# A change to a kernel

A Trainium2 kernel in raw Bass for eight cores. Each change is traced through the code before it is run; then its result is given, and at the end why.

## The inputs

From the reference program:

~~~python
kernel_name = 'mk_prb_d1_jaxref_1024_3732dc'
def setup_inputs(seed: int = 0):
    np.random.seed(seed)
    _w = jnp.asarray
    def _L0_attn_setup():
        import jax, jax.numpy as jnp
        import numpy as np
        B, T, D, H = (4, 2048, 1024, 16)
        HD = D // H
        def l2_norm(x, eps=1e-12):
            return x / jnp.maximum(jnp.linalg.norm(x, axis=-1, keepdims=True), eps)
        key = jax.random.key(seed)
        ks = jax.random.split(key, 11)
        std = 0.02
        w = lambda k, shape: jax.random.normal(k, shape, jnp.float32) * std
        return dict(x=jax.random.normal(ks[0], (B, T, D), jnp.float32), Wq=w(ks[1], (D, D)), Wk=w(ks[2], (D, D)), Wv=w(ks[3], (D, D)), Wgamma=w(ks[4], (D, H)), Wf1=w(ks[5], (D, HD)), Wf2=w(ks[6], (HD, D)), Wog1=w(ks[7], (D, HD)), Wog2=w(ks[8], (HD, D)), norm_w=jnp.ones((D,), jnp.float32), Wo=w(ks[9], (D, D)))
    _L0_attn_in = _L0_attn_setup()
    def _L0_ffn_setup():
        import jax, jax.numpy as jnp
        import numpy as np
        D_IN, D_HID = (1024, 4096)
        def _ternary(key, shape):
            return jax.random.randint(key, shape, -1, 2).astype(jnp.float32)
        def _tlin(x, w, s):
            return jnp.einsum('bsi,oi->bso', x, w) * s
        key = jax.random.key(seed)
        ks = jax.random.split(key, 12)
        inv = lambda fan: 1.0 / np.sqrt(fan).astype(np.float32)
        return {'x': jax.random.normal(ks[0], (4, 2048, D_IN), dtype=jnp.float32), 'w1_w': _ternary(ks[1], (D_HID, D_IN)), 'w1_s': jax.random.uniform(ks[2], (D_HID,), dtype=jnp.float32) * inv(D_IN), 'w2_w': _ternary(ks[3], (D_HID, D_IN)), 'w2_s': jax.random.uniform(ks[4], (D_HID,), dtype=jnp.float32) * inv(D_IN), 'h1_w': _ternary(ks[5], (D_HID, D_HID)), 'h1_s': jax.random.uniform(ks[6], (D_HID,), dtype=jnp.float32) * inv(D_HID), 'h2_w': _ternary(ks[7], (D_HID, D_HID)), 'h2_s': jax.random.uniform(ks[8], (D_HID,), dtype=jnp.float32) * inv(D_HID), 'w3_w': _ternary(ks[9], (D_IN, D_HID)), 'w3_s': jax.random.uniform(ks[10], (D_IN,), dtype=jnp.float32) * inv(D_HID)}
    _L0_ffn_in = _L0_ffn_setup()
    _d = {
        "L0_attn_x": _L0_attn_in["x"],
        "L0_attn_Wq": _L0_attn_in["Wq"],
        "L0_attn_Wk": _L0_attn_in["Wk"],
        "L0_attn_Wv": _L0_attn_in["Wv"],
        "L0_attn_Wgamma": _L0_attn_in["Wgamma"],
        "L0_attn_Wf1": _L0_attn_in["Wf1"],
        "L0_attn_Wf2": _L0_attn_in["Wf2"],
        "L0_attn_Wog1": _L0_attn_in["Wog1"],
        "L0_attn_Wog2": _L0_attn_in["Wog2"],
        "L0_attn_norm_w": _L0_attn_in["norm_w"],
        "L0_attn_Wo": _L0_attn_in["Wo"],
        "L0_ffn_w1_w": _L0_ffn_in["w1_w"],
        "L0_ffn_w1_s": _L0_ffn_in["w1_s"],
        "L0_ffn_w2_w": _L0_ffn_in["w2_w"],
        "L0_ffn_w2_s": _L0_ffn_in["w2_s"],
        "L0_ffn_h1_w": _L0_ffn_in["h1_w"],
        "L0_ffn_h1_s": _L0_ffn_in["h1_s"],
        "L0_ffn_h2_w": _L0_ffn_in["h2_w"],
        "L0_ffn_h2_s": _L0_ffn_in["h2_s"],
        "L0_ffn_w3_w": _L0_ffn_in["w3_w"],
        "L0_ffn_w3_s": _L0_ffn_in["w3_s"],
    }
    _x0 = _d["L0_attn_x"]
    _d["L0_attn_x"] = jax.random.normal(jax.random.fold_in(jax.random.key(seed), 1), (8, 4096, 1024), dtype=_x0.dtype)
    del _x0
    return _d
~~~

## The kernel

This version passes the check below. Parts that the changes do not touch are left out, as marked.

~~~python
import numpy as np
import ml_dtypes
import concourse.bass as bass
import concourse.mybir as mybir
from concourse.bass_utils import run_bass_kernel_spmd
from contextlib import ExitStack
BF16 = mybir.dt.bfloat16
F32 = mybir.dt.float32
AF = mybir.ActivationFunctionType
ALU = mybir.AluOpType
AX = mybir.AxisListType
BND = ml_dtypes.bfloat16
T, D, NH, HD, CH = 4096, 1024, 16, 64, 64
BT = 1024
NB = T // BT
NT = T // 128
SBK = 16
def _tile_ocp(w):
    din, dout = w.shape
    dc, oc = din // 128, dout // 128
    return np.ascontiguousarray(
        w.reshape(dc, 128, oc, 128).transpose(2, 1, 0, 3).reshape(oc, 128, dc * 128))
def host_prepare(inputs):
    g = lambda n: np.ascontiguousarray(np.asarray(inputs[n], dtype=np.float32))
    cm = {}
# ... lines 26 to 32 left out
    for nm, k in (("s1", "L0_ffn_w1_s"), ("s2", "L0_ffn_w2_s"),
                  ("sh1", "L0_ffn_h1_s"), ("sh2", "L0_ffn_h2_s"),
                  ("s3", "L0_ffn_w3_s")):
        cm[nm] = np.ascontiguousarray(g(k).reshape(-1, 128).T)
    by_half = np.arange(1024).reshape(8, 2, 64).transpose(1, 0, 2).reshape(-1)
    for nm, k in (("wq", "L0_attn_Wq"), ("wk", "L0_attn_Wk")):
        cm[nm] = np.ascontiguousarray(g(k).reshape(8, 128, 1024))
# ... lines 40 to 47 left out
    cm["actc"] = np.tile(np.array([[1e-5, 1.0, 4e-5, 0.0]], np.float32), (128, 1))
# ... lines 49 to 51 left out
        np.concatenate([np.concatenate([su, iu], 1)] * 2, 0)).astype(BND)
    lc = np.zeros((128, 128), np.float32)
    lc[0:64, 0:64] = iu
    lc[64:128, 64:128] = iu
    cm["lcum"] = lc.astype(BND)
    cm["ident"] = np.eye(128).astype(BND)
    sel = np.zeros((128, 2), np.float32)
    sel[63, 0] = sel[127, 1] = 1.0
    cm["sel"] = sel.astype(BND)
    cm["lcum2"] = (lc + np.eye(128, dtype=np.float32)).astype(BND)
    xs = [np.ascontiguousarray(np.asarray(inputs["L0_attn_x"][b], np.float32)) for b in range(8)]
    return cm, xs
def declare_io(nc):
    d = {}
    def di(name, shape, dtype, kind="ExternalInput"):
        d[name] = nc.dram_tensor(name, list(shape), dtype, kind=kind).ap()
    di("x", (T, D), F32)
    di("xT", (D, T), F32)
    for nm in ("wq", "wk", "wv"):
        di(nm, (8, 128, 1024), F32)
    di("wgam", (128, 128), F32)
    di("f1og1", (128, 1024), F32)
    di("f2og2", (128, 1024), F32)
    di("w12", (16, 128, 4096), F32)
    di("h1t", (32, 128, 4096), F32)
    di("h2t", (32, 128, 4096), F32)
    di("w3t", (8, 128, 4096), F32)
    di("wot", (8, 128, 1024), F32)
    for nm, n in (("s1", 32), ("s2", 32), ("sh1", 32), ("sh2", 32), ("s3", 8), ("nw", 8)):
        di(nm, (128, n), F32)
    di("actc", (128, 4), F32)
    di("mask", (128, 128), BF16)
    di("lcum", (128, 128), BF16)
    di("ident", (128, 128), BF16)
    di("sel", (128, 2), BF16)
    di("lcum2", (128, 128), BF16)
    di("y", (8, 128, T), F32, kind="ExternalOutput")
    for nm in ("hd1", "hd2", "hd3"):
        di(nm, (32, 128, T), BF16, kind="Internal")
    di("pd", (64, 2, 64, 8, 64), BF16, kind="Internal")
    for nm in ("nd", "ed"):
        di(nm, (64, 16, 64, 64), BF16, kind="Internal")
    di("fmd", (NT, 128, 2048), BF16, kind="Internal")
    di("vd", (64, 2, 64, 512), BF16, kind="Internal")
    di("kd", (64, 2, 64, 512), BF16, kind="Internal")
    di("ond", (8, 128, T), BF16, kind="Internal")
    return d
def unit_places():
    pre, place, tail = list(range(16)), {}, []
    n = 16
    for tk in range(NT):
        b = tk // 8
        cnt = ((1, 1, 0, 1, 1, 1, 1), (1, 1, 1, 1, 1, 1, 2), (1, 1, 1, 1, 1, 1, 2), (1, 1, 0, 1, 1, 1, 1))[b]
        for k in range(7):
            place[tk, k] = list(range(n, n + cnt[k]))
            n += cnt[k]
    tail = list(range(n, 256))
    return pre, place, tail
def build_program():
    nc = bass.Bass("TRN2", target_bir_lowering=False)
    io = declare_io(nc)
    stack = ExitStack()
    PRE, PLACE, TAIL = unit_places()
    def unit_ot(nu):
        u = nu % 64
        return (u // 2, u % 2) if nu >= 4 else (u % 2, u // 2)
    def sem(name):
        return stack.enter_context(nc.semaphore("s_" + name))
    def sem2(name):
        return [sem(name + "0"), sem(name + "1")]
    def sem3(name):
        return [sem(name + "0"), sem(name + "1"), sem(name + "2")]
    def sem4(name):
        return [sem(name + "%d" % i) for i in range(4)]
    def sb(name, shape, dtype, st):
        return st.enter_context(nc.sbuf_tensor(name, shape, dtype))
    with stack:
        lcum = sb("c_lcum", [128, 128], BF16, stack)
        lcum2 = sb("c_lcum2", [128, 128], BF16, stack)
        mask = sb("c_mask", [128, 128], BF16, stack)
        ident = sb("c_ident", [128, 128], BF16, stack)
        sel = sb("c_sel", [128, 2], BF16, stack)
        actc = sb("c_actc", [128, 4], F32, stack)
        s1c = sb("c_s1", [128, 32], F32, stack)
        s2c = sb("c_s2", [128, 32], F32, stack)
        sh1c = sb("c_sh1", [128, 32], F32, stack)
        sh2c = sb("c_sh2", [128, 32], F32, stack)
        s3c = sb("c_s3", [128, 8], F32, stack)
        nwc = sb("c_nw", [128, 8], F32, stack)
# ... lines 141 to 146 left out
        dn01 = stack.enter_context(nc.psum_tensor("dn01", [128, 1024], F32))
        b23 = stack.enter_context(nc.psum_tensor("b23", [128, 1024], F32))
        b45 = stack.enter_context(nc.psum_tensor("b45", [128, 1024], F32))
        b67 = stack.enter_context(nc.psum_tensor("b67", [128, 1024], F32))
# ... lines 151 to 155 left out
            gkb = sb("gkb", [128, 1024], BF16, st)
            em = sb("em", [128, 1024], BF16, st)
            ep = sb("ep", [128, 1024], BF16, st)
            ea = sb("ea", [128, 1024], BF16, st)
            za = sb("za", [128, 1024], F32, st)
# ... lines 161 to 180 left out
        HB = [sb("HB%d" % i, [128, 32 * BT], BF16, stack) for i in range(2)]
        with ExitStack() as st:
            E = sb("E", [128, 4096], F32, st)
            N = sb("N", [128, 4096], BF16, st)
# ... lines 185 to 208 left out
        E_STORES = 8 * SBK
        s_const, s_pw, s_wqkv = sem("const"), sem("pw"), sem3("wqkv")
        s_wl = sem3("wl")
        s_xl, s_bn, s_mv, s_lnr, s_rs, s_xnm, s_xT = (
            sem2("xl"), sem("bn"), sem("mv"), sem("lnr"), sem("rs"), sem("xnm"), sem("xt"))
        s_id, s_xp, s_actc = sem("id"), [sem("xp%d" % i) for i in range(6)], sem("actc")
        s_z, s_zc, s_q, s_qa, s_k, s_ka, s_ksq = (
            sem("z"), sem("zc"), sem("q"), sem("qa"), sem("k"), sem("ka"), sem("ksq"))
        s_ss, s_ssm, s_rl, s_rn, s_kn = sem("ss"), sem("ssm"), sem("rl"), sem("rn"), sem("kn")
        s_gm, s_ga, s_gp, s_v, s_vc, s_vs = (
            sem("gm"), sem("ga"), sem("gp"), sem("v"), sem("vc"), sem2("vs"))
        s_gk, s_abs, s_ez, s_ln1, s_mn, s_gkb = (
            sem("gk"), sem("abs"), sem("ez"), sem("ln1"), sem("mn"), sem("gkb"))
        s_c1, s_c2, s_ep, s_em, s_ea = sem("c1"), sem("c2"), sem("ep"), sem("em"), sem("ea")
        s_kb, s_eg, s_ab, s_pk = sem("kb"), sem("eg"), sem("ab"), sem("pk")
        s_xe, s_pT, s_fk, s_fa, s_fq = sem("xe"), sem("pT"), sem("fk"), sem("fa"), sem("fq")
        s_dm, s_dc, s_ks, s_fs = sem("dm"), sem("dc"), sem2("ks"), sem2("fs")
        s_oT, s_oe = sem("oT"), sem("oe")
        s_ap, s_ape, s_ns = sem("ap"), sem("ape"), sem("ns")
        s_l1a, s_l1b, s_l1t, s_l1h = sem("l1a"), sem("l1b"), sem("l1t"), sem("l1h")
        s_hs, s_hl, s_hm, s_hg = sem2("hs"), sem2("hl"), sem("hm"), sem("hg")
        s_nl, s_inv, s_e16, s_es = sem("nl"), sem("inv"), sem("e16"), sem("es")
        s_rr, s_bi = sem2("rr"), sem("bi")
# ... lines 232 to 239 left out
        def chunk_place(h):
            c, pos = h // 7, h % 7
            return (c, pos) if c < 64 else (None, pos)
        def pe_unit(e, nu, both=True):
            b, u = nu // 64, nu % 64
            oc, ts = unit_ot(nu)
            slot, bk = nu // 4, nu % 2
            r = ring[slot % 3]
            w = (oc % 2) * 2048
            if nu % 4 == 0:
                e.wait_ge(s_wl[slot % 3], SBK * (slot // 3 + 1))
            if nu == 0:
                e.wait_ge(s_xe, 4)
            if nu == 2 or (u == 0 and b):
                e.wait_ge(s_xe, 8 * (b + 1))
            if nu >= 2:
                e.wait_ge(s_l1t, nu - 1)
            for dc in range(8):
                mm = e.matmul(dn01[:, bk * 512:bk * 512 + 512], r[:, w + dc * 128:w + dc * 128 + 128],
                              xn[b % 2][:, dc, ts * 512:ts * 512 + 512], start=(dc == 0), stop=(dc == 7))
            mm.then_inc(s_l1a, 1)
            if not both:
                return
            pe_unit_b(e, nu)
        def pe_unit_b(e, nu):
            b, u = nu // 64, nu % 64
            oc, ts = unit_ot(nu)
            bk = nu % 2
            r = ring[nu // 4 % 3]
            if nu >= 2:
                e.wait_ge(s_l1h, nu - 1)
            w = (oc % 2) * 2048 + 1024
            for dc in range(8):
                mm = e.matmul(b23[:, bk * 512:bk * 512 + 512], r[:, w + dc * 128:w + dc * 128 + 128],
                              xn[b % 2][:, dc, ts * 512:ts * 512 + 512], start=(dc == 0), stop=(dc == 7))
            mm.then_inc(s_l1b, 1)
        def pe_proj(e, tk, kind):
            b, c0 = tk // 8, (tk % 8) * 128
            for hf in range(2):
                for dc in range(8):
                    mm = e.matmul(b45[:, hf * 512:hf * 512 + 512], xn[b % 2][:, dc, c0:c0 + 128],
                                  wqkv[:, kind, dc, hf * 512:hf * 512 + 512], start=(dc == 0), stop=(dc == 7))
            return mm
        def pe_xnt(e, j):
            P = b45 if j >= 8 or j % 2 == 0 else b67
            e.wait_ge(s_xnm, j + 1)
            if 2 <= j < 8:
                e.wait_ge(s_xe, j - 1)
            for dc in range(8):
                mm = e.matmul(P[:, dc * 128:dc * 128 + 128], xnt_of(j)[:, dc * 128:dc * 128 + 128], ident[:],
                              start=True, stop=True)
            mm.then_inc(s_xT, 1)
        def pe_pack(e, tk, kind):
            if kind == 0:
# ... lines 294 to 300 left out
            for p in range(8):
                m = kind * 1024 + p * 128
                mm = e.matmul(b67[:, p * 128:p * 128 + 128], pack[tk % 2][:, m:m + 128], ident[:],
                              start=True, stop=True)
            mm.then_inc(s_pT, 1)
        def pe_dec(e, tk):
            e.wait_ge(s_ep, tk + 1)
            for p in range(8):
                mm = e.matmul(b67[:, 528 + 2 * p:530 + 2 * p], ep[:, p * 128:p * 128 + 128], sel[:],
                              start=True, stop=True, skip_group_check=True)
            mm.then_inc(s_dm, 1)
        def pe_ap(e, tk, half):
            F = fm[tk % 2]
            for pl in range(4):
                p = half * 4 + pl
                for hp in range(2):
                    r0 = hp * 64
                    o0 = hp * 512 + pl * 128
                    for c in range(2):
                        mm = e.matmul(b67[c * 64:c * 64 + 64, o0:o0 + 128], F[r0:r0 + 64, p, c * 64:c * 64 + 64],
                                      F[r0:r0 + 64, 8 + p:24:8, c * 64:c * 64 + 64],
                                      start=True, stop=True, tile_position=(r0, c * 64), skip_group_check=True)
            mm.then_inc(s_ap, 1)
        def tensor_p1(e):
            e.wait_ge(s_id, SBK)
            for j in range(4):
                pe_xnt(e, j)
            for nu in PRE[0:2]:
                pe_unit(e, nu)
            for j in range(4, 8):
                pe_xnt(e, j)
            for nu in PRE[2:]:
                pe_unit(e, nu)
            e.wait_ge(s_const, 10 * SBK)
            for tk in range(NT):
                b, c0 = tk // 8, (tk % 8) * 128
                if tk % 8 == 0:
                    e.wait_ge(s_xe, 8 * (b + 1))
                if tk:
                    e.wait_ge(s_ep, tk)
                    e.wait_ge(s_em, tk)
                else:
                    e.wait_ge(s_wqkv[0], 8 * SBK)
                pe_proj(e, tk, 0).then_inc(s_q, 1)
                if tk:
                    e.wait_ge(s_ea, tk)
                if tk % 4 == 0:
                    if tk == 0:
                        e.wait_ge(s_pw, 3 * SBK)
                    for dc in range(8):
                        mm = e.matmul(b67[:, 0:512], f1og1[:, dc * 128:dc * 128 + 128],
                                      xn[b % 2][:, dc, c0:c0 + 512], start=(dc == 0), stop=(dc == 7))
                    mm.then_inc(s_z, 1)
                for dc in range(8):
                    mm = e.matmul(b67[:, 512:528], xn[b % 2][:, dc, c0:c0 + 128], wgam[:, dc * 16:dc * 16 + 16],
# ... lines 356 to 361 left out
                if tk:
                    e.wait_ge(s_zc, tk // 4 + 1)
                    e.wait_ge(s_ga, tk + 1)
                    e.wait_ge(s_dc, tk)
                    pe_pack(e, tk - 1, 0)
# ... lines 367 to 401 left out
                if tk:
                    e.wait_ge(s_ape, 2 * tk - 1)
                    pe_ap(e, tk - 1, 1)
                for nu in PLACE[tk, 5]:
                    pe_unit(e, nu)
                e.wait_ge(s_gkb, tk + 1)
                if tk + 8 < NT:
                    e.wait_ge(s_xe, tk + 9)
                for hf in range(2):
                    mm = e.matmul(b45[:, hf * 512:hf * 512 + 512], lcum[:], gkb[:, hf * 512:hf * 512 + 512],
                                  start=True, stop=True)
                mm.then_inc(s_c1, 1)
                if tk:
                    e.wait_ge(s_ape, 2 * tk)
                else:
                    e.wait_ge(s_ga, 1)
                for hf in range(2):
                    mm = e.matmul(b67[:, hf * 512:hf * 512 + 512], lcum2[:], gkb[:, hf * 512:hf * 512 + 512],
                                  start=True, stop=True)
                mm.then_inc(s_c2, 1)
                for nu in PLACE[tk, 6]:
                    pe_unit(e, nu)
            for k, nu in enumerate(TAIL):
                pe_unit(e, nu)
                if k == 1:
                    e.wait_ge(s_ea, NT)
                    pe_dec(e, NT - 1)
                if k == 2:
                    e.wait_ge(s_dc, NT)
# ... lines 431 to 438 left out
                if k == 6:
                    e.wait_ge(s_ape, 2 * NT - 1)
                    pe_ap(e, NT - 1, 1)
        def pe_half_group(e, Gd, half):
# ... lines 443 to 460 left out
        def tensor_p2(e):
            for Gd in range(256):
                pe_half_group(e, Gd, 0)
                pe_half_group(e, Gd, 1)
# ... lines 465 to 524 left out
        def pe_ot(e, tk, hf):
            if hf == 0:
                e.wait_ge(s_on, tk + 1)
            if tk or hf:
                e.wait_ge(s_oe, 2 * tk + hf)
            for i in range(4):
                m = hf * 512 + i * 128
                mm = e.matmul(b67[:, 512 + i * 128:640 + i * 128], gt[tk % 2][:, m:m + 128], ident[:],
                              start=True, stop=True, skip_group_check=True)
            mm.then_inc(s_oT, 1)
        def turn_place(h):
            t, q = h // 14 - 1, h % 14
            return (t, q - 4) if 0 <= t < NT and q in (4, 5) else (None, None)
        def tensor_p3(e):
            for h in range(512):
                pe_half_group(e, 256 + h // 2, h % 2)
                c, pos = chunk_place(h)
                if c is not None:
                    pe_chain(e, c, pos)
                tk, hf = turn_place(h)
                if tk is not None:
                    pe_ot(e, tk, hf)
# ... lines 547 to 579 left out
        def xb_of(j):
            return xb[j % 2] if j >= 6 else (xb[0], xb[1], za, mn, ksq, kn)[j]
        def xnt_of(j):
            return xnt[j % 2] if j >= 6 else (xnt[0], xnt[1], em, ep, ea, gkb)[j]
        def dve_ln_stats(e, j):
            x = xb_of(j)
            if j < 8:
                e.wait_ge(s_xp[j % 6], SBK * (j // 6 + 1))
            else:
                e.wait_ge(s_xl[j % 2], SBK * (j // 2 - 3))
            if j:
                e.wait_ge(s_mv, j)
            e.bn_stats(st6[:, 0:6], x[:, 0:512]).then_inc(s_bn, 1)
            e.bn_stats(st6[:, 6:12], x[:, 512:1024]).then_inc(s_bn, 1)
            e.wait_ge(s_bn, 2 * (j + 1))
            if j >= 2:
                e.wait_ge(s_xnm, j - 1)
            e.bn_aggr(mv[:, (j % 2) * 2:(j % 2) * 2 + 2], st6[:]).then_inc(s_mv, 1)
        def dve_ln_norm(e, j):
            e.wait_ge(s_rs, j + 1)
            e.wait_ge(s_mv, j + 1)
            if j >= 6:
                e.wait_ge(s_xT, j - 5 if j < 8 else j - 1)
            e.tensor_scalar(xnt_of(j)[:], xb_of(j)[:], mv[:, (j % 2) * 2:(j % 2) * 2 + 1],
                            rst[:, j % 2:j % 2 + 1], op0=ALU.subtract, op1=ALU.mult).then_inc(s_xnm, 1)
        def dve_unit(e, nu):
            oc, ts = unit_ot(nu)
            bk, O = nu % 2, (nu // 64) * 32 + oc
            e.wait_ge(s_l1b, nu + 1)
            e.wait_ge(s_l1t, nu + 1)
            if ts == 0 and O >= 2:
                e.wait_ge(s_hs[O % 2], SBK * (O // 2))
            e.scalar_tensor_tensor(hst[O % 2][:, ts * 512:ts * 512 + 512], b23[:, bk * 512:bk * 512 + 512],
                                   s2c[:, oc:oc + 1], tsl[bk][:], op0=ALU.mult, op1=ALU.mult).then_inc(s_l1h, 1)
        def dve_ape(e, tk, half):
            n = 2 * tk + half
            e.wait_ge(s_ap, n + 1)
            if half == 0 and tk:
                e.wait_ge(s_ns, 12 * SBK * tk)
            e.tensor_tensor(npt[:, half].rearrange("p a h t -> p h a t"),
                            b67[:].rearrange("p (h a t) -> p h a t", h=8, a=2),
                            mask[:].rearrange("p (a t) -> p a t", a=2).unsqueeze(1).broadcast_to((128, 8, 2, 64)),
                            op=ALU.mult).then_inc(s_ape, 1)
        def dve_fm(e, tk, kind):
            pb = tk % 2
            e.wait_ge(s_pT, 3 * tk + kind + 1)
            if kind == 2 and tk >= 2:
                e.wait_ge(s_fs[pb], SBK * (tk // 2))
            e.tensor_copy(fm[pb][:, kind * 8:kind * 8 + 8, :].rearrange("p a b -> p (a b)"),
                          b67[:]).then_inc(s_fk if kind == 0 else s_fq, 1)
        def vector_p1(e):
            for j in range(9):
                if j < 8:
                    dve_ln_stats(e, j)
                if j:
                    dve_ln_norm(e, j - 1)
            e.wait_ge(s_const, 10 * SBK)
            for nu in PRE[0:2]:
                dve_unit(e, nu)
            dve_ln_stats(e, 8)
            dve_ln_norm(e, 8)
            for nu in PRE[2:]:
                dve_unit(e, nu)
            for tk in range(NT):
                pb, j = tk % 2, tk + 9
                if j < NT:
# ... lines 646 to 648 left out
                if tk:
                    dve_fm(e, tk - 1, 0)
                e.wait_ge(s_ksq, tk + 1)
                if tk:
                    e.wait_ge(s_rl, tk)
                e.reduce_sum(ss[:], h16(ksq[:]), axis=AX.X).then_inc(s_ss, 1)
                e.wait_ge(s_ss, tk + 1)
                e.tensor_scalar(ss[:], ss[:], 1e-24, None, op0=ALU.max).then_inc(s_ssm, 1)
                if PLACE[tk, 2]:
                    for nu in PLACE[tk, 1]:
                        dve_unit(e, nu)
                e.wait_ge(s_ga, tk + 1)
                if tk:
                    e.wait_ge(s_eg, tk)
                e.tensor_scalar(gp[:], tg[:], -0.5, -0.5, op0=ALU.mult, op1=ALU.add).then_inc(s_gp, 1)
                e.wait_ge(s_v, tk + 1)
                if tk >= 2:
                    e.wait_ge(s_vs[pb], 2 * SBK * (tk // 2))
                e.tensor_copy(vb[pb][:], b45[:]).then_inc(s_vc, 1)
                for nu in PLACE[tk, 2] or PLACE[tk, 1]:
                    dve_unit(e, nu)
                if tk:
                    dve_fm(e, tk - 1, 2)
                e.wait_ge(s_abs, tk + 1)
                if tk:
                    e.wait_ge(s_gkb, tk)
                e.tensor_scalar(mn[:], b45[:], 0.0, None, op0=ALU.min).then_inc(s_mn, 1)
                if tk:
                    dve_ape(e, tk - 1, 0)
                e.wait_ge(s_mn, tk + 1)
                e.wait_ge(s_ln1, tk + 1)
                if tk:
                    e.wait_ge(s_c2, tk)
                e.tensor_tensor(gkb[:], mn[:], za[:], op=ALU.subtract).then_inc(s_gkb, 1)
                e.wait_ge(s_rn, tk + 1)
                e.wait_ge(s_ka, tk + 1)
                if tk:
                    e.wait_ge(s_ab, tk)
                e.tensor_tensor(h16(kn[:]), h16(kb[pb][:]), rn[:].unsqueeze(-1).broadcast_to((128, 16, 64)),
                                op=ALU.mult).then_inc(s_kn, 1)
                if j < NT:
                    dve_ln_norm(e, j)
                for nu in PLACE[tk, 3] + PLACE[tk, 4]:
                    dve_unit(e, nu)
                if tk:
                    dve_ape(e, tk - 1, 1)
                for nu in PLACE[tk, 5]:
                    dve_unit(e, nu)
                e.wait_ge(s_em, tk + 1)
                e.wait_ge(s_kn, tk + 1)
                if tk >= 2:
                    e.wait_ge(s_pT, 3 * (tk - 1))
                    e.wait_ge(s_ks[pb], 2 * SBK * (tk // 2))
                e.tensor_tensor(pack[pb][:, 0:1024], kn[:], em[:], op=ALU.mult).then_inc(s_kb, 1)
                e.wait_ge(s_kb, tk + 1)
                e.tensor_copy(kt[pb][:].rearrange("p (h a b) -> p a h b", h=2, a=8),
                              pack[pb][:, 0:1024].rearrange("p (a h b) -> p a h b", h=2, a=8)).then_inc(s_kt, 1)
                e.wait_ge(s_ea, tk + 1)
                e.wait_ge(s_gp, tk + 1)
                e.tensor_tensor(h16(ea[:]), h16(ea[:]), gp[:].unsqueeze(-1).broadcast_to((128, 16, 64)),
                                op=ALU.mult).then_inc(s_eg, 1)
                e.wait_ge(s_ep, tk + 1)
                e.wait_ge(s_qa, tk + 1)
                e.tensor_tensor(pack[pb][:, 2048:3072], qb[pb][:], ep[:], op=ALU.mult).then_inc(s_pk, 1)
                e.wait_ge(s_eg, tk + 1)
                e.tensor_tensor(pack[pb][:, 1024:2048], kn[:], ea[:], op=ALU.mult).then_inc(s_ab, 1)
                for nu in PLACE[tk, 6]:
                    dve_unit(e, nu)
# ... lines 717 to 770 left out
        def dve_gstat(e, tk):
            g = gt[tk % 2]
            e.wait_ge(s_gm2[tk % 2], 4 * SBK * (tk // 2 + 1))
            if tk:
                e.wait_ge(s_gv, tk)
            e.bn_stats(gst[:, 0:6], g[:, 0:512]).then_inc(s_gb, 1)
            e.bn_stats(gst[:, 6:12], g[:, 512:1024]).then_inc(s_gb, 1)
            e.wait_ge(s_gb, 2 * (tk + 1))
            if tk:
                e.wait_ge(s_on, tk)
            e.bn_aggr(gmv[:], gst[:]).then_inc(s_gv, 1)
        def dve_oln(e, tk):
            g = gt[tk % 2]
            e.wait_ge(s_gr, tk + 1)
            e.wait_ge(s_gv, tk + 1)
            e.tensor_scalar(g[:], g[:], gmv[:, 0:1], grs[:, 0:1],
                            op0=ALU.subtract, op1=ALU.mult).then_inc(s_on, 1)
        def vector_p3(e):
            e.wait_ge(s_es, E_STORES)
            e.memset(Sst[:], 0.0).then_inc(s_bi, 1)
            e.wait_ge(s_bi, 1)
            for h in range(452):
                c, pos = chunk_place(h)
                if c is not None:
                    dve_chain(e, c, pos)
                if h == 450:
                    dve_gstat(e, NT - 1)
                if h == 451:
                    dve_oln(e, NT - 1)
        def vector_p4(e):
# ... lines 801 to 805 left out
            for n in range(64):
# ... lines 807 to 812 left out
                e.scalar_tensor_tensor(b, pf[:, ts * 512:ts * 512 + 512], s3c[:, oc:oc + 1], b,
                                       op0=ALU.mult, op1=ALU.add).then_inc(s_y1, 1)
                e.wait_ge(s_y1, n + 1)
                e.wait_ge(s_fW, n + 1)
                e.tensor_tensor(b, b, pw[:, ts * 512:ts * 512 + 512], op=ALU.add).then_inc(s_y, 1)
        def act_rstd(e, j):
            r = rst[:, j % 2:j % 2 + 1]
            e.wait_ge(s_mv, j + 1)
            e.activation(r, mv[:, (j % 2) * 2 + 1:(j % 2) * 2 + 2], AF.Ln, bias=actc[:, 0:1]).then_inc(s_lnr, 1)
            e.wait_ge(s_lnr, j + 1)
            e.activation(r, r, AF.Exp, scale=-0.5).then_inc(s_rs, 1)
        def act_xe(e, j):
            P = b45 if j >= 8 or j % 2 == 0 else b67
            b, c0 = j // 8, (j % 8) * 128
            e.wait_ge(s_xT, j + 1)
            e.copy(xn[b % 2][:, :, c0:c0 + 128], P[:].rearrange("p (a b) -> p a b", a=8)).then_inc(s_xe, 1)
        def act_dec(e, tk):
            e.wait_ge(s_dm, tk + 1)
            e.copy(dec[:, 2 * tk:2 * tk + 2, :].rearrange("q c p -> q p c"),
                   b67[:, 528:544].rearrange("q (p c) -> q p c", c=2)).then_inc(s_dc, 1)
        def act_fa(e, tk):
            pb = tk % 2
            e.wait_ge(s_pT, 3 * tk + 2)
            if tk >= 2:
                e.wait_ge(s_fs[pb], SBK * (tk // 2))
            e.copy(fm[pb][:, 8:16, :].rearrange("p a b -> p (a b)"), b67[:]).then_inc(s_fa, 1)
        def act_unit(e, nu):
            oc, bk = unit_ot(nu)[0], nu % 2
            e.wait_ge(s_l1a, nu + 1)
            if nu >= 2:
                e.wait_ge(s_l1h, nu - 1)
            e.activation(tsl[bk][:], dn01[:, bk * 512:bk * 512 + 512], AF.Silu,
                         scale=s1c[:, oc:oc + 1]).then_inc(s_l1t, 1)
        def act_xload(e, j):
            e.dma_start(out=xb_of(j)[:], in_=io["x"][j * 128:j * 128 + 128, :]).then_inc(s_xp[j % 6], SBK)
        def scalar_p1(e):
# ... lines 849 to 851 left out
                act_xload(e, j)
            e.wait_ge(s_actc, SBK)
            for j in range(8):
                act_rstd(e, j)
                if j in (2, 3):
                    e.wait_ge(s_xnm, j - 1)
                    act_xload(e, j + 4)
                if 0 < j < 5:
                    act_xe(e, j - 1)
            e.wait_ge(s_const, 10 * SBK)
            for nu in PRE[0:2]:
                act_unit(e, nu)
            for j in range(4, 8):
                act_xe(e, j)
            act_rstd(e, 8)
            for nu in PRE[2:]:
                act_unit(e, nu)
            for tk in range(NT):
                pb, j = tk % 2, tk + 9
                e.wait_ge(s_q, tk + 1)
                if tk >= 2:
                    e.wait_ge(s_pk, tk - 1)
                e.activation(qb[pb][:], b45[:], AF.Silu).then_inc(s_qa, 1)
                if tk % 4 == 0:
                    e.wait_ge(s_z, tk // 4 + 1)
                    e.copy(zog[:, tk * 128:tk * 128 + 512], b67[:, 0:512]).then_inc(s_zc, 1)
                e.wait_ge(s_gm, tk + 1)
                if tk:
                    e.wait_ge(s_dm, tk)
                    e.wait_ge(s_gp, tk)
                e.activation(tg[:], b67[:, 512:528], AF.Tanh, scale=0.5).then_inc(s_ga, 1)
                if tk:
                    act_dec(e, tk - 1)
# ... lines 885 to 887 left out
                if tk >= 2:
                    e.wait_ge(s_kn, tk - 1)
                e.activation(kb[pb][:], b45[:], AF.Silu).then_inc(s_ka, 1)
                e.wait_ge(s_ka, tk + 1)
                if tk:
                    e.wait_ge(s_ss, tk)
                e.square(ksq[:], kb[pb][:]).then_inc(s_ksq, 1)
                for nu in PLACE[tk, 1]:
                    act_unit(e, nu)
                if tk:
                    act_fa(e, tk - 1)
                for nu in PLACE[tk, 2]:
                    act_unit(e, nu)
                e.wait_ge(s_gk, tk + 1)
                if tk:
                    e.wait_ge(s_gkb, tk)
                e.activation(za[:], b45[:], AF.Abs).then_inc(s_abs, 1)
                e.wait_ge(s_abs, tk + 1)
                e.activation(za[:], za[:], AF.Exp, scale=-1.0).then_inc(s_ez, 1)
                e.wait_ge(s_ez, tk + 1)
                e.activation(za[:], za[:], AF.Ln, bias=actc[:, 1:2]).then_inc(s_ln1, 1)
                if j < NT:
                    act_rstd(e, j)
                e.wait_ge(s_ssm, tk + 1)
                if tk:
                    e.wait_ge(s_kn, tk)
                e.activation(rn[:], ss[:], AF.Ln).then_inc(s_rl, 1)
                e.wait_ge(s_rl, tk + 1)
                e.activation(rn[:], rn[:], AF.Exp, scale=-0.5).then_inc(s_rn, 1)
                for nu in PLACE[tk, 3]:
                    act_unit(e, nu)
                if tk + 8 < NT:
                    act_xe(e, tk + 8)
                for k in (4, 5):
                    for nu in PLACE[tk, k]:
                        act_unit(e, nu)
                e.wait_ge(s_c1, tk + 1)
                if tk:
                    e.wait_ge(s_pk, tk)
                e.activation(ep[:], b45[:], AF.Exp).then_inc(s_ep, 1)
                if tk:
                    e.wait_ge(s_kb, tk)
                e.activation(em[:], b45[:], AF.Exp, scale=-1.0).then_inc(s_em, 1)
                e.wait_ge(s_c2, tk + 1)
                if tk:
                    e.wait_ge(s_ab, tk)
                e.activation(ea[:], b67[:], AF.Exp).then_inc(s_ea, 1)
                for nu in PLACE[tk, 6]:
                    act_unit(e, nu)
            for k, nu in enumerate(TAIL):
                if k == 0:
                    e.wait_ge(s_v, NT)
                if k < 8:
                    dma_hload(e, 0, 4 * k, 4 * k + 4)
                act_unit(e, nu)
                if k == 1:
# ... lines 944 to 946 left out
        def act_gelu(e, Gd):
            k, G = Gd // 256, Gd % 256
            oc, ts, bk = (G % 64) // 2, G % 2, Gd % 2
            O = 128 + Gd // 2
            e.wait_ge(s_hm, Gd + 1)
            if ts == 0:
                e.wait_ge(s_hs[O % 2], SBK * (O // 2))
            e.activation(hst[O % 2][:, ts * 512:ts * 512 + 512], dn01[:, bk * 512:bk * 512 + 512], AF.Gelu,
                         scale=(sh1c if k == 0 else sh2c)[:, oc:oc + 1]).then_inc(s_hg, 1)
        def act_hstore(e, Gd):
            k, blk, oc, O = 1 + Gd // 256, (Gd % 256) // 64, (Gd % 64) // 2, 128 + Gd // 2
            e.wait_ge(s_hg, Gd + 1)
            e.dma_start(out=hds[k][oc, :, blk * BT:blk * BT + BT], in_=hst[O % 2][:]).then_inc(s_hs[O % 2], SBK)
        def scalar_p2(e):
            for Gd in range(256):
                act_gelu(e, Gd)
                if Gd % 2:
                    act_hstore(e, Gd)
                J, ts = Gd // 2, Gd % 2
                g, q = J // 14, J % 14
                if g < 8 and q in (11, 12):
                    if q == 11 and ts == 0:
                        e.wait_ge(s_inv, 126 * (g + 1))
                    c = ((q - 11) * 2 + ts) * 1024
                    e.copy(N[:, c:c + 1024], E[:, c:c + 1024]).then_inc(s_e16, 1)
        def act_chain(e, c, pos):
            tk, cp = c // 2, c % 2
            if pos == 2:
                e.wait_ge(s_um, c + 1)
                e.copy(Usb[:], b45[:, 0:512]).then_inc(s_U, 1)
                if cp == 0 and tk:
                    act_grs(e, tk - 1)
            if pos == 4:
                e.wait_ge(s_og, c + 1)
                if c:
                    e.wait_ge(s_g, c)
                e.activation(th[:], b45[:, 512:1024], AF.Tanh, scale=0.5).then_inc(s_th, 1)
        def act_oe(e, tk, hf):
            e.wait_ge(s_oT, 2 * tk + hf + 1)
            if hf == 0 and tk:
                e.wait_ge(s_os, SBK * tk)
            e.copy(oT[:, hf * 4:hf * 4 + 4, :].rearrange("p a b -> p (a b)"), b67[:, 512:1024]).then_inc(s_oe, 1)
        def act_grs(e, tk):
            e.wait_ge(s_gv, tk + 1)
            e.activation(grs[:], gmv[:, 1:2], AF.Ln, bias=actc[:, 2:3]).then_inc(s_gl, 1)
            e.wait_ge(s_gl, tk + 1)
            e.activation(grs[:], grs[:], AF.Exp, scale=-0.5).then_inc(s_gr, 1)
# ... lines 994 to 1007 left out
        def slot_free(e, n):
            m = n - 3
            if m < 0:
                return
            if m < 64:
                e.wait_ge(s_l1b, 4 * (m + 1))
            elif m < 320:
                e.wait_ge(s_hm, 2 * (m - 63))
            else:
                e.wait_ge(s_fF, 2 * (m - 319))
        def slot_load(e, n):
            slot_free(e, n)
            if n < 64:
                src = io["w12"][n % 16]
            elif n < 192:
                src = io["h1t"][(n - 64) % 32]
            elif n < 320:
                src = io["h2t"][(n - 192) % 32]
            else:
                src = io["w3t"][(n - 320) % 8]
            e.dma_start(out=ring[n % 3][:], in_=src).then_inc(s_wl[n % 3], SBK)
# ... lines 1029 to 1052 left out
        def sp_hstore(e, O):
            blk, oc = O // 32, O % 32
            e.wait_ge(s_l1h, 2 * (O + 1) if O else 3)
            e.dma_start(out=hds[0][oc, :, blk * BT:blk * BT + BT], in_=hst[O % 2][:]).then_inc(s_hs[O % 2], SBK)
        def dma_hload(e, n, d0, d1):
# ... lines 1058 to 1069 left out
        def sp_units(e, us):
            for nu in us:
                if nu % 2:
                    sp_hstore(e, nu // 2)
        def sp_xload(e, j):
            e.wait_ge(s_xnm, j - 1)
            e.dma_start(out=xb[j % 2][:], in_=io["x"][j * 128:j * 128 + 128, :]).then_inc(s_xl[j % 2], SBK)
        def sp_kd(e, tk):
            pb = tk % 2
            e.wait_ge(s_kt, tk + 1)
            for c in range(2):
                e.dma_start(out=io["kd"][2 * tk + c].rearrange("h s w -> s h w"),
                            in_=kt[pb][c * 64:c * 64 + 64, :].rearrange("p (h w) -> p h w", h=2)).then_inc(s_ks[pb], SBK)
        def sp_fmd(e, tk):
            pb = tk % 2
            e.wait_ge(s_fa, tk + 1)
            e.wait_ge(s_fq, tk + 1)
            e.dma_start(out=io["fmd"][tk], in_=fm[pb][:, 8:24, :].rearrange("p a b -> p (a b)")).then_inc(s_fs[pb], SBK)
        def sp_npt(e, tk):
            e.wait_ge(s_ape, 2 * (tk + 1))
            for c in range(2):
                for hf in range(2):
                    e.dma_start(out=io["pd"][2 * tk + c, :, :, hf * 4:hf * 4 + 4, :].rearrange("h s p t -> s h (p t)"),
                                in_=npt[c * 64:c * 64 + 64, hf, 1].rearrange("s (h p) t -> s h (p t)", h=2)
                                ).then_inc(s_ns, SBK)
                    for hp in range(2):
                        u = hp * 8 + hf * 4
                        e.dma_start(out=io["nd"][2 * tk + c, u:u + 4].rearrange("u s t -> s u t"),
                                    in_=npt[c * 64:c * 64 + 64, hf, 0, hp * 4:hp * 4 + 4, :]).then_inc(s_ns, SBK)
        def sync_p1(e):
            for nm, dst in (("mask", mask), ("lcum", lcum), ("lcum2", lcum2), ("sel", sel), ("nw", nwc),
                            ("s1", s1c), ("s2", s2c), ("sh1", sh1c), ("sh2", sh2c), ("s3", s3c)):
                e.dma_start(out=dst[:], in_=io[nm][:]).then_inc(s_const, SBK)
            sp_xload(e, 8)
            sp_xload(e, 9)
            sp_units(e, PRE)
            for tk in range(NT):
                pb, j = tk % 2, tk + 10
                if j < NT:
                    sp_xload(e, j)
                if tk:
                    sp_kd(e, tk - 1)
                sp_units(e, PLACE[tk, 0])
                sp_units(e, PLACE[tk, 1])
                e.wait_ge(s_vc, tk + 1)
                for c in range(2):
                    e.dma_start(out=io["vd"][2 * tk + c].rearrange("h s w -> s h w"),
                                in_=vb[pb][c * 64:c * 64 + 64, :].rearrange("p (h w) -> p h w", h=2)
                                ).then_inc(s_vs[pb], SBK)
                for k in (2, 3, 4):
                    sp_units(e, PLACE[tk, k])
                if tk:
                    sp_fmd(e, tk - 1)
                    sp_npt(e, tk - 1)
                for k in (5, 6):
                    sp_units(e, PLACE[tk, k])
            for k, nu in enumerate(TAIL):
                if k == 2:
                    sp_kd(e, NT - 1)
                sp_units(e, (nu,))
                if k == 7:
                    sp_fmd(e, NT - 1)
                    sp_npt(e, NT - 1)
                if k == 15:
                    for s, v in ((s_kn, NT), (s_ab, NT), (s_pk, NT), (s_kb, NT), (s_eg, NT), (s_dm, NT),
                                 (s_gkb, NT), (s_c2, NT), (s_ss, NT), (s_ksq, NT), (s_xT, NT), (s_pT, 3 * NT),
                                 (s_vs[0], 32 * SBK), (s_vs[1], 32 * SBK),
                                 (s_ks[0], 32 * SBK), (s_ks[1], 32 * SBK), (s_kt, NT)):
                        e.wait_ge(s, v)
        def sp_nload(e, g):
            if g:
                e.wait_ge(s_es, SBK * g)
            e.dma_start(out=N[:], in_=io["nd"][8 * g:8 * g + 8].rearrange("c u s t -> (c u) (s t)")).then_inc(s_nl, SBK)
        def sp_estore(e, g):
            e.wait_ge(s_e16, 4 * (g + 1))
            e.dma_start(out=io["ed"][8 * g:8 * g + 8].rearrange("c u s t -> (c u) (s t)"), in_=N[:]).then_inc(s_es, SBK)
        def sp_records(e, tk):
# ... lines 1147 to 1150 left out
            for dst, src in ((fmr[tb][:].rearrange("p a b -> p (a b)"), io["fmd"][tk]),
                             (kr[tb][:], io["kd"][c2].rearrange("c h s w -> (h s) c w")),
                             (vr[tb][:], io["vd"][c2].rearrange("c h s w -> (h s) c w")),
                             (pr[tb][:].rearrange("p c a b -> p c (a b)"),
                              io["pd"][c2].rearrange("c h s p t -> (h s) c (p t)"))):
                e.dma_start(out=dst, in_=src).then_inc(s_rr[tb], SBK)
            for c in range(2):
                for hp in range(2):
# ... lines 1159 to 1179 left out
        def sync_p3(e):
            for h in range(512):
# ... lines 1182 to 1187 left out
                J = h // 4
# ... lines 1189 to 1201 left out
        def sp_gmove(e, c):
            tk, cp = c // 2, c % 2
            e.wait_ge(s_g, c + 1)
            if cp == 0 and tk >= 2:
                e.wait_ge(s_oT, 2 * (tk - 1))
            for hp in range(2):
                r0 = 64 - hp * 64
                e.dma_start(out=gt[tk % 2][cp * 64:cp * 64 + 64, hp * 512:hp * 512 + 512],
                            in_=gw[r0:r0 + 64, :]).then_inc(s_gm2[tk % 2], SBK)
        def sp_oln(e, hh, i):
            if hh >= 3:
                e.wait_ge(s_fW, 16 * ((hh - 3) // 2) + 15 + (hh - 3) % 2)
            e.dma_start(out=oln[hh % 3][:, 2 * i:2 * i + 2, :],
                        in_=io["ond"][2 * i:2 * i + 2, :, hh * 512:hh * 512 + 512].rearrange("d f t -> f d t")
                        ).then_inc(s_ol[hh % 3], SBK)
        def sp_fx(e, n):
            m, ts = n // 2, n % 2
            blk, oc = m // 8, m % 8
            if n >= 4:
                e.wait_ge(s_ys[n % 4], SBK * (n // 4))
            t0 = blk * BT + ts * 512
            e.dma_start(out=xy[n % 4], in_=io["xT"][oc * 128:oc * 128 + 128, t0:t0 + 512]).then_inc(s_fx[n % 4], SBK)
# ... lines 1224 to 1246 left out
            def _(e):
                tensor_p1(e)
                tensor_p2(e)
                tensor_p3(e)
                tensor_p4(e)
            @block.vector
            def _(e):
                vector_p1(e)
                vector_p2(e)
                vector_p3(e)
                vector_p4(e)
            @block.scalar
            def _(e):
                scalar_p1(e)
                scalar_p2(e)
                scalar_p3(e)
            @block.gpsimd
            def _(e):
                gpsimd_all(e)
            @block.sync
            def _(e):
                sync_p1(e)
                sync_p2(e)
                sync_p3(e)
                sync_p4(e)
    return nc
def kernel(**inputs):
    cm, xs = host_prepare(inputs)
# ... lines 1275 to 1288 left out
~~~

## The check

Each version is built for the chip and then run in the instruction-level simulator with its race detector on. The run must end, and the outputs must be finite and agree with the reference within bounds. A version can fail by a data race, a semaphore race, a deadlock, NaN or inf, wrong values, a read of memory that it has not written, or a refusal by the build. The simulator fills memory that was never written with NaN and refuses most reads of bytes that still belong to an earlier tile. The race detector takes semaphore waits and drains, with what follows from them, as order. Queue order serves between TensorE's matmuls and transposes, except in the row-tile case below; on another engine it does not order a compute instruction's write after an earlier compute instruction's read, whatever the distance. It also counts as data races, when nothing orders them, two engines on one PSUM bank and 32-partition quadrant, reads included; two matmuls from different row tiles of one tiling mode into one bank and quadrant; and two Pool instructions in which different Q7 cores both read or both write the same 16 partitions, the cores being counted from each operand's start partition. A wait on an engine's compute instruction covers its earlier compute instructions. Most reads of SBUF or PSUM bytes last written under another tensor's name are refused, padding included.

## Change 1, to the kernel above

~~~diff
--- before.py
+++ after.py
@@ -58,7 +58,6 @@
     sel = np.zeros((128, 2), np.float32)
     sel[63, 0] = sel[127, 1] = 1.0
     cm["sel"] = sel.astype(BND)
-    cm["lcum2"] = (lc + np.eye(128, dtype=np.float32)).astype(BND)
     xs = [np.ascontiguousarray(np.asarray(inputs["L0_attn_x"][b], np.float32)) for b in range(8)]
     return cm, xs
 def declare_io(nc):
@@ -84,7 +83,6 @@
     di("lcum", (128, 128), BF16)
     di("ident", (128, 128), BF16)
     di("sel", (128, 2), BF16)
-    di("lcum2", (128, 128), BF16)
     di("y", (8, 128, T), F32, kind="ExternalOutput")
     for nm in ("hd1", "hd2", "hd3"):
         di(nm, (32, 128, T), BF16, kind="Internal")
@@ -127,7 +125,6 @@
         return st.enter_context(nc.sbuf_tensor(name, shape, dtype))
     with stack:
         lcum = sb("c_lcum", [128, 128], BF16, stack)
-        lcum2 = sb("c_lcum2", [128, 128], BF16, stack)
         mask = sb("c_mask", [128, 128], BF16, stack)
         ident = sb("c_ident", [128, 128], BF16, stack)
         sel = sb("c_sel", [128, 2], BF16, stack)
@@ -219,7 +216,7 @@
             sem("gm"), sem("ga"), sem("gp"), sem("v"), sem("vc"), sem2("vs"))
         s_gk, s_abs, s_ez, s_ln1, s_mn, s_gkb = (
             sem("gk"), sem("abs"), sem("ez"), sem("ln1"), sem("mn"), sem("gkb"))
-        s_c1, s_c2, s_ep, s_em, s_ea = sem("c1"), sem("c2"), sem("ep"), sem("em"), sem("ea")
+        s_c1, s_gs, s_ep, s_em, s_ea = sem("c1"), sem("gs"), sem("ep"), sem("em"), sem("ea")
         s_kb, s_eg, s_ab, s_pk = sem("kb"), sem("eg"), sem("ab"), sem("pk")
         s_xe, s_pT, s_fk, s_fa, s_fq = sem("xe"), sem("pT"), sem("fk"), sem("fa"), sem("fq")
         s_dm, s_dc, s_ks, s_fs = sem("dm"), sem("dc"), sem2("ks"), sem2("fs")
@@ -331,7 +328,7 @@
                 pe_xnt(e, j)
             for nu in PRE[2:]:
                 pe_unit(e, nu)
-            e.wait_ge(s_const, 10 * SBK)
+            e.wait_ge(s_const, 9 * SBK)
             for tk in range(NT):
                 b, c0 = tk // 8, (tk % 8) * 128
                 if tk % 8 == 0:
@@ -339,11 +336,12 @@
                 if tk:
                     e.wait_ge(s_ep, tk)
                     e.wait_ge(s_em, tk)
+                    e.wait_ge(s_gs, tk)
                 else:
                     e.wait_ge(s_wqkv[0], 8 * SBK)
                 pe_proj(e, tk, 0).then_inc(s_q, 1)
-                if tk:
-                    e.wait_ge(s_ea, tk)
+                if tk >= 2:
+                    e.wait_ge(s_ape, 2 * (tk - 1))
                 if tk % 4 == 0:
                     if tk == 0:
                         e.wait_ge(s_pw, 3 * SBK)
@@ -411,14 +409,6 @@
                     mm = e.matmul(b45[:, hf * 512:hf * 512 + 512], lcum[:], gkb[:, hf * 512:hf * 512 + 512],
                                   start=True, stop=True)
                 mm.then_inc(s_c1, 1)
-                if tk:
-                    e.wait_ge(s_ape, 2 * tk)
-                else:
-                    e.wait_ge(s_ga, 1)
-                for hf in range(2):
-                    mm = e.matmul(b67[:, hf * 512:hf * 512 + 512], lcum2[:], gkb[:, hf * 512:hf * 512 + 512],
-                                  start=True, stop=True)
-                mm.then_inc(s_c2, 1)
                 for nu in PLACE[tk, 6]:
                     pe_unit(e, nu)
             for k, nu in enumerate(TAIL):
@@ -633,7 +623,7 @@
                     dve_ln_stats(e, j)
                 if j:
                     dve_ln_norm(e, j - 1)
-            e.wait_ge(s_const, 10 * SBK)
+            e.wait_ge(s_const, 9 * SBK)
             for nu in PRE[0:2]:
                 dve_unit(e, nu)
             dve_ln_stats(e, 8)
@@ -678,7 +668,8 @@
                 e.wait_ge(s_mn, tk + 1)
                 e.wait_ge(s_ln1, tk + 1)
                 if tk:
-                    e.wait_ge(s_c2, tk)
+                    e.wait_ge(s_gs, tk)
+                    e.wait_ge(s_c1, tk)
                 e.tensor_tensor(gkb[:], mn[:], za[:], op=ALU.subtract).then_inc(s_gkb, 1)
                 e.wait_ge(s_rn, tk + 1)
                 e.wait_ge(s_ka, tk + 1)
@@ -694,6 +685,11 @@
                     dve_ape(e, tk - 1, 1)
                 for nu in PLACE[tk, 5]:
                     dve_unit(e, nu)
+                e.wait_ge(s_c1, tk + 1)
+                e.wait_ge(s_gkb, tk + 1)
+                e.wait_ge(s_em, tk + 1)
+                e.wait_ge(s_ep, tk + 1)
+                e.tensor_tensor(za[:], b45[:], gkb[:], op=ALU.add).then_inc(s_gs, 1)
                 e.wait_ge(s_em, tk + 1)
                 e.wait_ge(s_kn, tk + 1)
                 if tk >= 2:
@@ -858,7 +854,7 @@
                     act_xload(e, j + 4)
                 if 0 < j < 5:
                     act_xe(e, j - 1)
-            e.wait_ge(s_const, 10 * SBK)
+            e.wait_ge(s_const, 9 * SBK)
             for nu in PRE[0:2]:
                 act_unit(e, nu)
             for j in range(4, 8):
@@ -901,6 +897,7 @@
                 e.wait_ge(s_gk, tk + 1)
                 if tk:
                     e.wait_ge(s_gkb, tk)
+                    e.wait_ge(s_ea, tk)
                 e.activation(za[:], b45[:], AF.Abs).then_inc(s_abs, 1)
                 e.wait_ge(s_abs, tk + 1)
                 e.activation(za[:], za[:], AF.Exp, scale=-1.0).then_inc(s_ez, 1)
@@ -928,10 +925,10 @@
                 if tk:
                     e.wait_ge(s_kb, tk)
                 e.activation(em[:], b45[:], AF.Exp, scale=-1.0).then_inc(s_em, 1)
-                e.wait_ge(s_c2, tk + 1)
+                e.wait_ge(s_gs, tk + 1)
                 if tk:
                     e.wait_ge(s_ab, tk)
-                e.activation(ea[:], b67[:], AF.Exp).then_inc(s_ea, 1)
+                e.activation(ea[:], za[:], AF.Exp).then_inc(s_ea, 1)
                 for nu in PLACE[tk, 6]:
                     act_unit(e, nu)
             for k, nu in enumerate(TAIL):
@@ -1097,7 +1094,7 @@
                         e.dma_start(out=io["nd"][2 * tk + c, u:u + 4].rearrange("u s t -> s u t"),
                                     in_=npt[c * 64:c * 64 + 64, hf, 0, hp * 4:hp * 4 + 4, :]).then_inc(s_ns, SBK)
         def sync_p1(e):
-            for nm, dst in (("mask", mask), ("lcum", lcum), ("lcum2", lcum2), ("sel", sel), ("nw", nwc),
+            for nm, dst in (("mask", mask), ("lcum", lcum), ("sel", sel), ("nw", nwc),
                             ("s1", s1c), ("s2", s2c), ("sh1", sh1c), ("sh2", sh2c), ("s3", s3c)):
                 e.dma_start(out=dst[:], in_=io[nm][:]).then_inc(s_const, SBK)
             sp_xload(e, 8)
@@ -1132,7 +1129,7 @@
                     sp_npt(e, NT - 1)
                 if k == 15:
                     for s, v in ((s_kn, NT), (s_ab, NT), (s_pk, NT), (s_kb, NT), (s_eg, NT), (s_dm, NT),
-                                 (s_gkb, NT), (s_c2, NT), (s_ss, NT), (s_ksq, NT), (s_xT, NT), (s_pT, 3 * NT),
+                                 (s_gkb, NT), (s_c1, NT), (s_gs, NT), (s_ss, NT), (s_ksq, NT), (s_xT, NT), (s_pT, 3 * NT),
                                  (s_vs[0], 32 * SBK), (s_vs[1], 32 * SBK),
                                  (s_ks[0], 32 * SBK), (s_ks[1], 32 * SBK), (s_kt, NT)):
                         e.wait_ge(s, v)
~~~

### Trace

1. The hunks in diff order.
- Host, IO and SBUF: `lcum2` goes from `cm`, `declare_io` and the `sb` list (256 bytes per partition freed).
- Semaphores: `s_c2` gives way to `s_gs`, so the count is the same.
- `tensor_p1`, `vector_p1`, `scalar_p1`: the `s_const` wait drops from 10 to 9 times `SBK`.
- `tensor_p1` loop head: adds `s_gs, tk`; replaces `s_ea, tk` with `s_ape, 2*(tk-1)` for `tk >= 2`.
- `tensor_p1` loop end: the `lcum2` matmuls into b67 go, with waits `s_ape, 2*tk` and `s_ga, 1`.
- `vector_p1`: the gkb write now waits for `s_gs` and `s_c1`; a new add b45 + gkb -> za has four waits.
- `scalar_p1`: abs also waits for `s_ea, tk`; ea waits for `s_gs` and reads za.
- `sync_p1`: one constant load fewer; the final wait list gets `s_c1` and `s_gs` for `s_c2`.

2. Is the value the same? The old matrix was `lc + np.eye(128)`, so b67 held `lcum.T @ gkb + gkb`. The new add takes b45, which holds `lcum.T @ gkb` in fp32, plus the same bf16 gkb, into fp32 za. `AF.Exp` of that is the old ea, apart from summation rounding. The operands are one PSUM tensor and one SBUF tensor, each [128, 1024], with an SBUF output. The Trainium skill allows a VectorE instruction at most one tensor input from PSUM, and this one has exactly one.

3. Constant count. The loads left are mask, lcum, sel, nw, s1, s2, sh1, sh2, s3: nine. Nine increments of 16 give 144, and all three printed waits ask for 144. A further wait on `s_const` in the unprinted `gpsimd_all` cannot be seen.

4. Is the new read of b45 ordered? `mm.then_inc(s_c1, 1)` follows both halves of the cumsum, and the add waits for `s_c1, tk + 1`. ScalarE reads the same banks for ep and em, which would be a bank conflict with VectorE. The add waits for `s_ep, tk + 1` and `s_em, tk + 1`, so both reads have ended. Afterwards ACT's next b45 read is the `qb` activation of tk+1, behind `s_q, tk + 2`, and PE issues that projection only after `s_gs, tk + 1`.

5. The next writer of b45. Between c1(tk) and the next projection PE runs only `PLACE[tk, 6]`, which writes dn01 and b23. At the head of tk=1 it waits for `s_gs` >= 1; at tk=16 for 16; at tk=31 for 31. After tk=31 there is no next projection, but the TAIL at k=1 has `e.wait_ge(s_ea, NT)`, and ea(31) waits for `s_gs, 32`. Any later use of b45 by PE is therefore behind the last add.

6. The hazards on za. In trip tk ACT writes it with abs, exp and ln; VectorE reads it for gkb, then writes it in the add, then ACT reads it for ea. The add overwrites after an earlier VectorE read, which queue order does not protect in this check. The line `e.wait_ge(s_gkb, tk + 1)` in front of it does, and also makes gkb readable. The ACT accesses before it are covered by `s_ln1, tk + 1`, passed earlier on VectorE, and by em. The read by ea follows `s_gs, tk + 1`. In the next trip abs overwrites what ea read on the same engine: the added `e.wait_ge(s_ea, tk)` covers that, for instance 1 at tk=1 and 31 at tk=31. The first write of za in this phase is still abs at tk=0, which the diff leaves alone.

7. The hazards on gkb. In the token loop its readers are now c1 on PE and the add on VectorE. The write in trip tk waits for `s_gs, tk` and `s_c1, tk`, one for each reader.

8. Removed order on b67: can PE write z or gm too early? At tk=0 the `s_xe, 8` wait covers the transposes' readers. At tk=1 the earlier contents were z(0) and gm(0), read by ACT into zog and tg; `s_ep, 1` is a later ACT instruction and covers both. For tk=2 the last b67 user in trip 1 is `pe_ap(0, 1)`, read by `dve_ape(0, 1)`, which is the second `s_ape` increment. The new wait asks for 2*(2-1) = 2. At tk=31 it asks for 60, and trip 30 ended with `dve_ape(29, 1)`, the 60th. The same read also precedes the add in VectorE order, so `s_gs` covers it too.

9. The deleted waits as cover for something else. `s_ga, 1` at tk=0 protected tg's bank from c2, which is gone; `pe_pack(0, 0)` at tk=1 waits for `s_ga, 2`. `pe_dec` keeps `s_ep`, and its TAIL call follows `s_ea, NT`, whose chain through the add includes `dve_ape(30, 1)`. Some waits of `pe_pack` are unprinted. The old `s_ea, tk` could not have shown pack's writes complete, since ea precedes the multiply that fills columns 1024:2048.

10. The buffer ea once served as `xnt_of(4)`. ACT's first overwrite formerly came after `s_c2`; it now follows `s_gs, 1` and ACT's own `s_c1, 1`, both after the transposes on PE.

11. Can the waits close a cycle? In trip tk: gkb -> c1 -> ep -> em -> add -> ea. The em wait on `s_kb, tk` is for the previous trip's product, and ep's `s_pk, tk` likewise. VectorE reaches the add after `PLACE[tk, 5]`, whose PE and ACT parts precede c1 and ep. The kb product comes after the add and needs nothing that ea holds up. The next abs waits for an ea earlier on its own queue. At tk=0 none of the previous-trip waits apply; at tk=31 the chain is the same.

12. End of the phase. SP's list asks for `s_gs` and `s_c1` at NT=32, and each gets exactly 32 increments. ea(31)'s read of za is covered by `s_ab, NT`, because VectorE waits for `s_ea, 32` before that. HB lies over phase-1 space and is loaded during the TAIL after `s_v, NT`. Whether HB[0]'s bytes meet za depends on unprinted allocations and on `dma_hload`, so it remains a residual doubt. za was declared beside ep and em, which have readers after `s_v, NT` in the passing version as well.

13. Weighing. No printed line shows a fault. The riskiest new access is the add's read of b45 beside ScalarE and its write of za over the value gkb just read. The `s_ep`/`s_em` and `s_gkb` waits close those, and `s_ea, tk` closes the next trip. The remaining risk is in unprinted lines: the TAIL overlay and a leftover `s_const` wait. The forecast is a pass.

Verdict before the run: it passes the check (chance of passing: 88 in 100).

### Result

The version passed the check. It also gave the right result on a Trainium2 chip.

## Why change 1 passed

A near version failed with a data race:

~~~text
PsumBankConflict: PSUM bank conflict (core 0): DVE READ(b45) and the earlier Activation READ(b45) both use PSUM bank 4, partitions 0-31, and nothing orders them: the earlier instruction is Activation instruction #72 and engine DVE is only synchronized with Activation instructions through #70.
Prior Instruction I-41952 : ACT Activation out=[dt.bfloat16@em_set:[[1024, 128], [1, 1024]]] in=[dt.float32@b45_set:[[1024, 128], [1, 1024]], 0, -1, 0] func=ActivationFunctionType.Exp  update:S[s_em]++1
[cut]
~~~

From that version to this one:

~~~diff
--- before.py
+++ after.py
@@ -688,4 +688,6 @@
                 e.wait_ge(s_c1, tk + 1)
                 e.wait_ge(s_gkb, tk + 1)
+                e.wait_ge(s_em, tk + 1)
+                e.wait_ge(s_ep, tk + 1)
                 e.tensor_tensor(za[:], b45[:], gkb[:], op=ALU.add).then_inc(s_gs, 1)
                 e.wait_ge(s_em, tk + 1)
~~~

The change holds because the new add reads b45 only after ScalarE has finished with it. `e.tensor_tensor(za[:], b45[:], gkb[:], op=ALU.add)` puts VectorE on the banks that ScalarE reads for `ep` and `em`. The rule comes from the check and the message: two engines on one PSUM bank and 32-partition quadrant must be ordered, reads included. The Trainium skill agrees for trn2: a ScalarE read beside a VectorE read of one bank and quadrant raises a collision and returns wrong data.

The near version had only the `s_c1` and `s_gkb` waits there. `s_c1` shows that the cumsum is written, not that its readers are done. The message names the DVE read of b45 against Activation #72, an Exp that writes `em` and updates `s_em`, with DVE synchronized only through #70. The existing `e.wait_ge(s_em, tk + 1)` stood after the add, too late. The two lines added put `s_em` and `s_ep` in front. `em` follows `ep` on ScalarE, so the `s_em` wait covers both; dropping `s_ep` was not run.

The other new risks also close: `s_gkb` orders the za overwrite after VectorE's own read, `s_ea, tk` holds the next abs, and `s_gs` holds the next projection off b45.

The trace in hindsight. The forecast was right, and step 4 decided it: it named the ScalarE reads of b45, of which the near version's message reports the one for `em`, and the two waits that the near version lacked before the add.

Step 6 has a false detail: "The first write of za in this phase is still abs at tk=0". In `xb_of`, index 2 is za, so an x load writes it before `dve_ln_stats(e, 2)`, earlier in phase 1; abs at tk=0 is only its first write in the token loop. The verdict does not rest on it.

The pass settles, for the check, the doubts of steps 3, 9 and 12: any `s_const` wait in the unprinted lines, the unprinted `pe_pack` waits, and HB against za. Those steps rested partly on left-out lines.

To carry over. When a VectorE add replaces a matmul and reads a PSUM tensor that ScalarE also reads, check that the add itself waits for ScalarE's last read of that bank, not merely for the matmul that wrote it.
